# A change to a kernel

A Trainium2 kernel in Tile. Each change is traced through the code before it is run; then its result is given, and at the end why.

## The inputs

From the reference program:

~~~python
kernel_name = 'mk_adaln_attn_ffn_d2_seqx_r4_74af43'
~~~

The reference program's inputs, by name, type and shape:

~~~text
x: float32 [4, 512, 512]
fside_BxSxS_0: float32 [4, 512, 512]
cond_512: float32 [4, 128]
L0_cond_w: float32 [512]
L0_cond_u: float32 [512]
L0_attn_in_proj_w: float32 [2320, 512]
L0_attn_conv_w: float32 [1280, 4]
L0_attn_conv_b: float32 [1280]
L0_attn_dt_bias: float32 [16]
L0_attn_A_log: float32 [16]
L0_attn_D_skip: float32 [16]
L0_attn_norm_w: float32 [1024]
L0_attn_out_proj_w: float32 [512, 1024]
L0_cond2_w: float32 [512]
L0_cond2_u: float32 [512]
L0_ffn_gate_w: float32 [8, 512]
L0_ffn_gate_b: float32 [8]
L0_ffn_w1: float32 [8, 1024, 512]
L0_ffn_b1: float32 [8, 1024]
L0_ffn_w2: float32 [8, 512, 512]
L0_ffn_b2: float32 [8, 512]
L1_cond_w: float32 [512]
L1_cond_u: float32 [512]
L1_attn_w_q: float32 [512, 2048]
L1_attn_w_kv: float32 [512, 1024]
L1_attn_w_dense: float32 [2048, 512]
L1_cond2_w: float32 [512]
L1_cond2_u: float32 [512]
L1_ffn_gate_w: float32 [1408, 512]
L1_ffn_up_w: float32 [1408, 512]
L1_ffn_down_w: float32 [512, 1408]
L1_ffn_gate_s: float32 [1408]
L1_ffn_up_s: float32 [1408]
L1_ffn_down_s: float32 [512]
~~~

## The kernel

This version passes the check below. Parts that the changes do not touch are left out, as marked.

~~~python
from contextlib import ExitStack
import numpy as np
import concourse.bass as bass
import concourse.tile as tile
from concourse import mybir
from concourse.masks import make_identity
from concourse._compat import with_exitstack
F32 = mybir.dt.float32
I32 = mybir.dt.int32
AF = mybir.ActivationFunctionType
ALU = mybir.AluOpType
AX = mybir.AxisListType
PSUM = bass.MemoryType.PSUM
P = 128
B, T, C = 4, 512, 512
NC = C // P
NT = T // P
DI, DS, NH, HD, KC = 1024, 128, 16, 64, 4
CONV = DI + 2 * DS
NCV = CONV // P
NDI = DI // P
DPROJ = 2 * DI + 2 * DS + NH
E, I = 8, 512
NI = I // P
TOPK = 2
E30 = float(np.exp(np.float32(30.0)))
DEN_MIN = 1e-8
NQ = B * T // P
NBLK = (B * T * TOPK + E * (P - 1)) // P
HEADS, GROUPS, KVC = 16, 4, 128
HPG = HEADS // GROUPS
SCALE = KVC ** -0.5
MASKED = -1.0e30
INTER = 1408
NFF = INTER // P
_COLS = [
    ("wkv_w", 4 * NC),
    ("wkv_u", 4 * NC),
    ("condT", B),
    ("conv_w", NCV * KC),
    ("conv_b", NCV),
    ("norm_w", NDI),
    ("gate_s", NFF),
    ("up_s", NFF),
    ("down_s", NC),
]
_COL = {}
_n = 0
for _name, _w in _COLS:
    _COL[_name] = (_n, _n + _w)
    _n += _w
NCOLS = _n
_ROWS = [("dt_bias", NH), ("A_log", NH), ("D_skip", NH), ("gate_b", E)]
_ROW = {}
_n = 0
for _name, _w in _ROWS:
    _ROW[_name] = (_n, _n + _w)
    _n += _w
NROWS = _n
@with_exitstack
def block_kernel(ctx: ExitStack, tc: tile.TileContext, a: dict, out: bass.AP):
    nc = tc.nc
    const = ctx.enter_context(tc.tile_pool(name="const", bufs=1))
    dr = ctx.enter_context(tc.tile_pool(name="spill", bufs=1, space=bass.MemoryType.DRAM))
    rt = ctx.enter_context(tc.tile_pool(name="moe_r", bufs=1))
    wk = ctx.enter_context(tc.tile_pool(name="wkv", bufs=1))
    ps = ctx.enter_context(tc.tile_pool(name="ps", bufs=2, space=PSUM))
    def ps_mm(name):
        return ps.tile([P, 512], F32, tag="mm", name=name, bufs=4)
    def ps_tp(name):
        return ps.tile([P, 512], F32, tag="tp", name=name, bufs=2)
    def ps_acc(name):
        return ps.tile([P, 512], F32, tag="acc", name=name, bufs=2)
    cols = const.tile([P, NCOLS], F32, name="cols")
    nc.sync.dma_start(out=cols, in_=a["cols"])
    rows = const.tile([P, NROWS], F32, name="rows")
    nc.scalar.dma_start(out=rows, in_=a["rows"].partition_broadcast(P))
    def col(name, i=0, n=1):
        lo = _COL[name][0] + i
        return cols[:, lo : lo + n]
    def row(name):
        lo, hi = _ROW[name]
        return rows[:, lo:hi]
    ident = const.tile([P, P], F32, name="ident")
    make_identity(nc, ident)
    ones = const.tile([P, P], F32, name="ones")
    nc.gpsimd.memset(ones, 1.0)
    tri_le = const.tile([P, P], F32, name="tri_le")
    nc.gpsimd.affine_select(out=tri_le, in_=ones, compare_op=ALU.is_ge, fill=0.0, base=0,
                            pattern=[[1, P]], channel_multiplier=-1)
    tri_gt = const.tile([P, P], F32, name="tri_gt")
    nc.gpsimd.affine_select(out=tri_gt, in_=ones, compare_op=ALU.is_gt, fill=0.0, base=0,
                            pattern=[[-1, P]], channel_multiplier=1)
    tf_ps = ps_tp("tf_ps")
    nc.tensor.matmul(tf_ps[:, :B], lhsT=ones, rhs=col("condT", 0, B), start=True, stop=True)
    tf = const.tile([P, B], F32, name="tf")
    nc.scalar.activation(tf, tf_ps[:, :B], AF.Sigmoid)
    tf_dec = const.tile([P, B], F32, name="tf_dec")
    nc.vector.tensor_scalar(tf_dec, tf, 0.5, 0.5, ALU.mult, ALU.add)
    tf_out = const.tile([P, B], F32, name="tf_out")
    nc.vector.tensor_scalar(tf_out, tf, -0.1, -0.4, ALU.mult, ALU.add)
    ew = const.tile([P, 4 * NC], F32, name="ew")
    nc.scalar.activation(ew, col("wkv_w", 0, 4 * NC), AF.Exp)
    nc.scalar.activation(ew, ew, AF.Exp, scale=-1.0)
    decay = const.tile([P, 4 * NC, B], F32, name="decay")
# ... lines 106 to 111 left out
    fall = const.tile([P, 4 * NC, B], F32, name="fall")
    nc.vector.tensor_scalar(fall, decay, -1.0, 1.0, ALU.mult, ALU.add)
    nc.vector.scalar_tensor_tensor(fall, decay, 1.0, fall, ALU.add, ALU.mult)
    tiny = const.tile([P, 2], F32, name="tiny")
    nc.vector.memset(tiny[:, 0:1], DEN_MIN)
    nc.vector.memset(tiny[:, 1:2], -DEN_MIN)
    negA = const.tile([P, NH], F32, name="negA")
    nc.scalar.activation(negA, row("A_log"), AF.Exp)
    nc.vector.tensor_scalar(negA, negA, -1.0, None, ALU.mult)
    gts = [[dr.tile([P, NC, T], F32, name=f"g{l}_{b}") for b in range(B)] for l in range(4)]
    def gate_pair(l, b, c0, dst=None):
        num = wk.tile([P, 2, T], F32, tag="num", name="num", bufs=2)
        for i in range(2):
            cc = c0 + i
            lc = l * NC + cc
            d1 = decay[:, lc, b : b + 1]
            kt = wk.tile([P, T], F32, tag="kt", name="kt", bufs=2)
            nc.sync.dma_start(out=kt, in_=a["fT"][cc * P : (cc + 1) * P, b, :])
            ek = wk.tile([P, T], F32, tag="ek", name="ek")
            nc.vector.tensor_scalar(ek, kt, 30.0, None, ALU.min)
            nc.scalar.activation(ek, ek, AF.Exp)
            eu = wk.tile([P, T], F32, tag="eu", name="eu")
            nc.scalar.activation(eu, kt, AF.Exp, bias=col("wkv_u", lc))
            ekv = wk.tile([P, T], F32, tag="ekv", name="ekv")
            nc.vector.tensor_tensor(ekv, ek, kt, ALU.mult)
            def both_ways(e, s):
                nc.vector.tensor_tensor_scan(s, d1.to_broadcast([P, T]), e, 0.0, ALU.mult, ALU.add)
                f = wk.tile([P, T], F32, tag="f", name="f")
                nc.scalar.mul(f[:, : T - 1], s[:, : T - 1], fall[:, lc, b : b + 1])
                nc.vector.tensor_tensor_scan(
                    s[:, : T - 1][:, ::-1], d1.to_broadcast([P, T - 1]), f[:, : T - 1][:, ::-1],
                    s[:, T - 1 : T], ALU.mult, ALU.add,
                )
            both_ways(ekv, num[:, i, :])
            yield
            if i == 0:
                den = wk.tile([P, 2, T], F32, tag="den", name="den")
# ... lines 149 to 154 left out
            if i == 0:
                yield
        flat = lambda t: t.rearrange("p i t -> p (i t)")
        r = wk.tile([P, 2, T], F32, tag="rec", name="rec")
        nc.scalar.activation(flat(r), flat(den), AF.Relu, bias=tiny[:, 1:2])
        nc.scalar.activation(flat(r), flat(r), AF.Ln, bias=tiny[:, 0:1])
        nc.scalar.activation(flat(r), flat(r), AF.Exp, scale=-1.0)
        yield
        nc.vector.scalar_tensor_tensor(
            flat(den), flat(den), DEN_MIN, flat(r), ALU.max, ALU.mult
# ... lines 165 to 167 left out
        )
        g = num if dst is None else dst[:, c0 : c0 + 2, :]
        nc.vector.scalar_tensor_tensor(g, den, 2.0, num, ALU.subtract, ALU.mult)
        if dst is None:
            nc.sync.dma_start(out=gts[l][b][:, c0 : c0 + 2, :], in_=g)
        yield
    def make_gates():
        late = None
        for l, b in ((0, 1), (1, 0), (0, 2), (1, 1), (0, 3), (1, 2), (1, 3),
                     *((l, b) for l in (2, 3) for b in range(B))):
            for c0 in range(0, NC, 2):
                pair = gate_pair(l, b, c0)
                next(pair)
                yield
                if late is not None:
                    next(late[0])
                    made.update(late[1])
                for _ in range(3):
                    next(pair)
                    yield
                late = pair, [(l, b)] * (c0 + 2 == NC)
        next(late[0])
        made.update(late[1])
    made = set()
    making = make_gates()
    def pump(n=1):
        for _ in range(n):
            next(making, None)
    def apply_gate(g, xs):
        for cc in range(NC):
            th = wk.tile([P, T], F32, tag="th", name="th", bufs=2)
            n = xs.shape[-1]
            nc.scalar.activation(th[:, :n], xs[:, cc, :], AF.Tanh, scale=0.5)
            nc.vector.scalar_tensor_tensor(
                g[:, cc, :], th[:, :n], 1.0, g[:, cc, :], ALU.add, ALU.mult
            )
    def gated(l, b, xb, pool, part=slice(0, T), **kw):
        while (l, b) not in made:
            pump()
        n = part.stop - part.start
        g = pool.tile([P, NC, n], F32, **kw)
        nc.sync.dma_start(out=g, in_=gts[l][b][:, :, part])
        apply_gate(g, xb[:, :, part])
        return g
    rows_h = dr.tile([B * T, C], F32, name="rows_h")
    rows_o = dr.tile([NBLK * P, C], F32, name="rows_o")
    gw = rt.tile([P, NC, E], F32, name="gw")
    nc.scalar.dma_start(out=gw, in_=a["gate_wT"].rearrange("(k p) e -> p k e", p=P))
    before = rt.tile([P, E, E], F32, name="before")
# ... lines 217 to 219 left out
    tri_lt = rt.tile([P, P], F32, name="tri_lt")
    nc.gpsimd.affine_select(out=tri_lt, in_=ones, compare_op=ALU.is_gt, fill=0.0, base=0,
                            pattern=[[1, P]], channel_multiplier=-1)
    sel = rt.tile([P, E], F32, name="sel")
# ... lines 224 to 227 left out
    def count(name, pattern, mult=0, base=0):
        n = 1
        for _, k in pattern:
            n *= k
        ti = rt.tile([P, n], I32, name=f"{name}_i")
        nc.gpsimd.iota(ti, pattern=pattern, base=base, channel_multiplier=mult)
        tf_ = rt.tile([P, n], F32, name=name)
        nc.vector.tensor_copy(tf_, ti)
        return tf_
    lane = count("lane", [[1, P]])
    tok_id = count("tok_id", [[P, B * NT]], 1)
# ... lines 239 to 241 left out
    v_q = rt.tile([P, 1], F32, name="v_q")
    jk = rt.tile([P, E], F32, name="jk")
# ... lines 244 to 247 left out
    is1 = rt.tile([P, N2, E], F32, name="is1")
    is2 = rt.tile([P, N2, E], F32, name="is2")
    g1 = rt.tile([P, N2], F32, name="g1")
    g2 = rt.tile([P, N2], F32, name="g2")
    r1 = rt.tile([P, N2], F32, name="r1")
    r2 = rt.tile([P, N2], F32, name="r2")
    cnt = rt.tile([P, B * NT + 1, E], F32, name="cnt")
    nc.vector.memset(cnt[:, 0, :], 0.0)
    toks = rt.tile([P, P], F32, name="toks")
    def logits(h, b, lg, t0, nt):
# ... lines 258 to 273 left out
        for t in range(nt):
# ... lines 275 to 279 left out
            hr = wk.tile([P, C], F32, tag="th", name="hr", bufs=2)
            nc.scalar.copy(hr, ph_)
            lo = b * T + (t0 + t) * P
            nc.sync.dma_start(out=rows_h[lo : lo + P, :], in_=hr)
    def route(lg, b):
        n = NT * E
# ... lines 286 to 289 left out
        gt = wk.tile([P, NT, E, E], F32, tag="th", name="gt", bufs=2)
        nc.vector.tensor_tensor(gt, l_j, l_e, ALU.is_gt)
        eq = wk.tile([P, NT, E, E], F32, tag="th", name="eq", bufs=2)
# ... lines 293 to 297 left out
        rank = rt.tile([P, NT, E], F32, tag="rank", name="rank")
# ... lines 299 to 301 left out
        m = rt.tile([P, NT, E], F32, tag="m", name="m")
        nc.vector.tensor_scalar(m, rank, 2.0, None, ALU.is_lt)
        pc = ps_tp("pcnt")
        mm_ = m.rearrange("p t e -> p (t e)")
        nc.tensor.matmul(pc[:, :n], lhsT=tri_lt, rhs=mm_, start=True, stop=True)
        nc.tensor.matmul(pc[:, n : 2 * n], lhsT=ones, rhs=mm_, start=True, stop=True)
        for t in range(NT):
            bt = b * NT + t
# ... lines 310 to 316 left out
        for c, (ic, rc) in enumerate(((i1, r1[:, bt_]), (i2, r2[:, bt_]))):
            w = rt.tile([P, NT, E], F32, tag=f"w{c}", name=f"w{c}")
# ... lines 319 to 323 left out
            ve = rt.tile([P, NT], F32, tag=f"ve{c}", name=f"ve{c}")
            nc.vector.tensor_reduce(ve, w, AX.X, ALU.add)
            ri = rt.tile([P, NT], I32, tag=f"ri{c}", name=f"ri{c}")
            nc.vector.tensor_copy(ri, rc)
            qi = rt.tile([P, NT], I32, tag=f"qi{c}", name=f"qi{c}")
            nc.vector.tensor_scalar(qi, ri, 7, None, ALU.logical_shift_right)
            nc.vector.tensor_scalar(ri, ri, P - 1, None, ALU.bitwise_and)
            q = rt.tile([P, NT], F32, tag=f"q{c}", name=f"q{c}")
            nc.vector.tensor_copy(q, qi)
            nc.vector.tensor_tensor(q, q, ve, ALU.add)
            s_ = rt.tile([P, NT], F32, tag=f"s{c}", name=f"s{c}")
# ... lines 335 to 337 left out
        for t in range(NT):
            for c, (q, s_) in enumerate(vq):
                ov = rt.tile([P, P], F32, tag="ov", name="ov")
# ... lines 341 to 344 left out
                os_ = rt.tile([P, P], F32, tag="os", name="os")
                nc.vector.tensor_scalar(os_, lane, s_[:, t : t + 1], None, ALU.is_equal)
                nc.tensor.matmul(
                    pt[:, :P], lhsT=ov, rhs=os_, start=(t == 0 and c == 0),
                    stop=(t == NT - 1 and c == 1),
                )
        if b == 0:
# ... lines 352 to 362 left out
    def choose_experts(b, xb, parts, pool, **kw):
        lg = rt.tile([P, NT, E], F32, tag="lg", name="lg", bufs=2)
        nt = NT // parts
        for i in range(parts):
            h = gated(1, b, xb, pool, slice(i * nt * P, (i + 1) * nt * P), **kw)
            logits(h, b, lg, i * nt, nt)
        route(lg, b)
    xs_d = [dr.tile([P, NC, T], F32, name=f"xs{b}") for b in range(B)]
    with ExitStack() as ph:
        wx = ph.enter_context(tc.tile_pool(name="ssm_wx", bufs=1, reuse_waits="tile"))
        wz = ph.enter_context(tc.tile_pool(name="ssm_wz", bufs=1, reuse_waits="tile"))
        hp = ph.enter_context(tc.tile_pool(name="ssm_h", bufs=2, reuse_waits="tile"))
        sm = ph.enter_context(tc.tile_pool(name="ssm", bufs=1, reuse_waits="tile"))
        def load_x(b):
            xb = hp.tile([P, NC, T], F32, tag="x", name=f"x{b}")
            nc.scalar.dma_start(out=xb, in_=a["xT"][:, b, :].rearrange("(c p) t -> p c t", p=P))
            return xb
        first = hp.tile([P, NC, T], F32, tag="h", name="h0_0")
        for c0 in range(0, NC, 2):
            for _ in gate_pair(0, 0, c0, first):
                pass
        x = {0: load_x(0)}
        NX = DPROJ - DI
        wxb = wx.tile([P, NC, NX], F32, name="wxb")
        wzt = wz.tile([P, NC, DI], F32, name="wzt")
        wot = wz.tile([P, NDI, C], F32, name="wot")
        for k in range(NC):
            nc.sync.dma_start(out=wxb[:, k, :], in_=a["in_projT"][k * P : (k + 1) * P, DI:])
        for k in range(NC):
            nc.sync.dma_start(out=wzt[:, k, :], in_=a["in_projT"][k * P : (k + 1) * P, :DI])
        nc.sync.dma_start(out=wot, in_=a["out_projT"].rearrange("(k p) m -> p k m", p=P))
        def time_steps(h, b):
            pdt = ps_tp("pdt")
# ... lines 396 to 405 left out
            def small(name):
                return sm.tile([P, n], F32, tag=name, name=name)
# ... lines 408 to 429 left out
            dt = sm.tile([P, NT, NH], F32, tag="dt", name="dt", bufs=2)
# ... lines 431 to 433 left out
            dA = sm.tile([P, NT, NH], F32, tag="dA", name="dA", bufs=2)
            nc.vector.tensor_tensor(
                dA, dt, negA.unsqueeze(1).to_broadcast([P, NT, NH]), ALU.mult
            )
            return dt, dA
        def conv_chunk(h, m):
            pc = ps_mm("pc")
# ... lines 441 to 448 left out
            acc = sm.tile([P, T], F32, tag="xc", name=f"xc{m}", bufs=NCV + 2)
# ... lines 450 to 461 left out
            nc.scalar.activation(acc, acc, AF.Silu)
            return acc
        def heads(ap16, hh):
            return ap16[:, hh * 8 : (hh + 1) * 8].unsqueeze(2).to_broadcast([P, 8, HD])
        def split(ap512):
            return ap512.rearrange("p (h d) -> p h d", d=HD)
        class Row:
            pass
        def start_row(b):
# ... lines 471 to 475 left out
            else:
                w.h = gated(0, b, x[b], hp, tag="h", name=f"h0_{b}")
            w.Bc = conv_chunk(w.h, NDI)
            w.Cc = conv_chunk(w.h, NDI + 1)
            w.dt, w.dA = time_steps(w.h, b)
            w.xc = []
            w.state = None
            return w
        def more_x(w, n):
            for _ in range(n):
                if len(w.xc) < NDI:
                    w.xc.append(conv_chunk(w.h, len(w.xc)))
        class Tile_:
            pass
        def start_tile(w, t):
            u = Tile_()
            u.w, u.t = w, t
            u.tok = slice(t * P, (t + 1) * P)
            u.first, u.last = t == 0, t == NT - 1
            u.zs = []
            for hh in range(2):
# ... lines 497 to 505 left out
                zs = sm.tile([P, 512], F32, tag="zs", name="zs", bufs=3)
# ... lines 507 to 509 left out
            for i, m in enumerate((tri_le, tri_gt, ones)):
                nc.tensor.matmul(
                    pp[:, i * NH : (i + 1) * NH], lhsT=m, rhs=w.dA[:, t, :], start=True, stop=True
                )
            nc.tensor.matmul(pp[:, P : 2 * P], lhsT=w.Bc[:, u.tok], rhs=w.Cc[:, u.tok], start=True, stop=True)
            nc.tensor.transpose(pp[:, 2 * P : 3 * P], w.Bc[:, u.tok], ident)
            u.ex = sm.tile([P, 3, NH], F32, tag="ex", name="ex", bufs=2)
            nc.scalar.activation(u.ex.rearrange("p a h -> p (a h)"), pp[:, : 3 * NH], AF.Exp)
            u.cb = sm.tile([P, P], F32, tag="cb", name="cb", bufs=2)
            nc.vector.tensor_tensor(u.cb, pp[:, P : 2 * P], tri_le, ALU.mult)
            u.bt = sm.tile([P, P], F32, tag="bt", name="bt", bufs=2)
            nc.scalar.copy(u.bt, pp[:, 2 * P : 3 * P])
            u.dte = sm.tile([P, NH], F32, tag="dte", name="dte", bufs=2)
            nc.vector.tensor_tensor(u.dte, w.dt[:, t, :], u.ex[:, 1, :], ALU.mult)
            u.y = sm.tile([P, DI], F32, tag="y", name="y", bufs=2)
            u.ss = sm.tile([P, 2], F32, tag="ss", name="ss", bufs=2)
            u.nxt = None
            if not u.last:
                u.nxt = sm.tile([P, DI], F32, tag="st", name="st", bufs=2)
            u.xdt, u.xde, u.lm = [], [], []
            return u
        def decays(u, hh):
            w, t = u.w, u.t
            ch = slice(hh * 512, (hh + 1) * 512)
            u.lm.append([])
            for q in range(2):
                h0 = hh * 8 + q * 4
                r = sm.tile([P, 4, P], F32, tag="r", name="r", bufs=2)
# ... lines 538 to 548 left out
                nc.tensor.matmul(
                    pseg, lhsT=tri_gt, rhs=r.rearrange("p h l -> p (h l)"), start=True, stop=True
                )
                lm = sm.tile([P, 4, P], F32, tag="lm", name="lm", bufs=4)
# ... lines 553 to 562 left out
            xdt = sm.tile([P, 512], F32, tag="xdt", name="xdt", bufs=2)
            nc.vector.tensor_tensor(split(xdt), split(pxt), heads(w.dt[:, t, :], hh), ALU.mult)
            u.xdt.append(xdt)
            if not u.last:
                xde = sm.tile([P, 512], F32, tag="xde", name="xde", bufs=2)
# ... lines 568 to 572 left out
        def outputs(u, hh):
# ... lines 574 to 576 left out
            for hd in range(8):
                nc.tensor.matmul(
                    pyd[:, hd * HD : (hd + 1) * HD],
                    lhsT=u.lm[hh][hd // 4][:, hd % 4, :],
                    rhs=u.xdt[hh][:, hd * HD : (hd + 1) * HD],
                    start=True,
                    stop=True,
                )
            if not u.first:
                pyo = ps_acc("pyo")
                nc.tensor.matmul(pyo, lhsT=w.Cc[:, u.tok], rhs=w.state[:, ch], start=True, stop=True)
                yo = sm.tile([P, 512], F32, tag="tmp", name="yo")
                nc.vector.tensor_tensor(split(yo), split(pyo), heads(u.ex[:, 0, :], hh), ALU.mult)
            nc.vector.tensor_tensor(y[:, ch], y[:, ch], pyd, ALU.add)
            if not u.last:
                pst = ps_acc("pst")
                nc.tensor.matmul(pst, lhsT=u.bt, rhs=u.xde[hh], start=True, stop=True)
                if u.first:
                    nc.scalar.copy(u.nxt[:, ch], pst)
                else:
# ... lines 597 to 599 left out
                    nc.vector.tensor_tensor(u.nxt[:, ch], u.nxt[:, ch], pst, ALU.add)
            if not u.first:
                nc.gpsimd.tensor_tensor(y[:, ch], y[:, ch], yo, ALU.add)
            nc.gpsimd.tensor_tensor(y[:, ch], y[:, ch], u.zs[hh], ALU.mult)
            sq = sm.tile([P, 512], F32, tag="tmp", name="sq")
# ... lines 605 to 607 left out
        def finish_tile(u):
            w, y = u.w, u.y
            v = sm.tile([P, 1], F32, tag="rv", name="rv", bufs=2)
            nc.gpsimd.tensor_tensor(v, u.ss[:, 0:1], u.ss[:, 1:2], ALU.add)
            nc.gpsimd.tensor_scalar(v, v, 1.0 / DI, 1e-5, ALU.mult, ALU.add)
            rs = sm.tile([P, 1], F32, tag="rs", name="rs", bufs=2)
            nc.vector.tensor_scalar(
                rs.bitcast(I32), v.bitcast(I32), -0.5, float(0x5F3759DF), ALU.mult, ALU.add
            )
            q = sm.tile([P, 1], F32, tag="rq", name="rq", bufs=2)
            for _ in range(3):
                nc.gpsimd.tensor_tensor(q, rs, rs, ALU.mult)
                nc.gpsimd.tensor_tensor(q, q, v, ALU.mult)
                nc.gpsimd.tensor_scalar(q, q, -0.5, 1.5, ALU.mult, ALU.add)
                nc.gpsimd.tensor_tensor(rs, rs, q, ALU.mult)
            nc.scalar.mul(y, y, rs)
            yT = sm.tile([P, NDI, P], F32, tag="yT", name="yT")
            for hh in range(2):
                pyt = ps_tp("pyt")
                for j in range(4):
                    c0 = (hh * 4 + j) * P
                    nc.tensor.transpose(pyt[:, j * P : (j + 1) * P], y[:, c0 : c0 + P], ident)
                if hh == 0:
                    nc.vector.tensor_tensor(
                        yT[:, :4, :],
                        pyt.rearrange("p (j t) -> p j t", t=P),
                        col("norm_w", 0, 4).unsqueeze(2).to_broadcast([P, 4, P]),
                        ALU.mult,
                    )
                else:
                    for j in range(4):
                        nc.scalar.mul(
                            yT[:, 4 + j, :], pyt[:, j * P : (j + 1) * P], col("norm_w", 4 + j)
                        )
            po = ps_acc("po")
            for m in range(NC):
                for k in range(NDI):
                    nc.tensor.matmul(
                        po[:, m * P : (m + 1) * P],
                        lhsT=wot[:, k, m * P : (m + 1) * P],
                        rhs=yT[:, k, :],
                        start=(k == 0),
                        stop=(k == NDI - 1),
                    )
            xs = x[w.b][:, :, u.tok]
            nc.vector.tensor_tensor(xs, xs, po.rearrange("p (m t) -> p m t", t=P), ALU.add)
            if u.last:
                nc.sync.dma_start(out=xs_d[w.b], in_=x[w.b])
        w = start_row(0)
        more_x(w, NDI)
# ... lines 658 to 660 left out
        for b in range(B):
            if b + 1 < B:
                x[b + 1] = load_x(b + 1)
            for t in range(NT):
                pump()
                decays(u, 1)
                last = t == NT - 1
                if t == NT - 2 and b + 1 < B:
                    following = start_row(b + 1)
                if last and b + 1 < B:
                    more_x(following, 4)
                pump()
                outputs(u, 0)
                if done is not None:
                    finish_tile(done)
                if b and t == 1:
                    choose_experts(b - 1, x[b - 1], 2, hp, tag="h1", name="h1", bufs=1)
                pump()
                nxt = None
                if not last:
                    nxt = start_tile(w, t + 1)
                elif b + 1 < B:
                    more_x(following, 4)
                    w = following
                    nxt = start_tile(w, 0)
                if nxt is not None:
                    decays(nxt, 0)
                pump()
                outputs(u, 1)
                done, u = u, nxt
        finish_tile(done)
        choose_experts(B - 1, x[B - 1], 1, hp, tag="h", name=f"h1_{B - 1}")
    gp = ctx.enter_context(tc.tile_pool(name="gates", bufs=4, reuse_waits="tile"))
    xpool = ctx.enter_context(tc.tile_pool(name="xres", bufs=1, reuse_waits="tile"))
    x = []
    for b in range(B):
        xb = xpool.tile([P, NC, T], F32, name=f"xr{b}")
        x.append(xb)
    with ExitStack() as ph:
        wm = ph.enter_context(tc.tile_pool(name="moe_w", bufs=1, reuse_waits="tile"))
        rb = ph.enter_context(tc.tile_pool(name="moe_b", bufs=1, reuse_waits="tile"))
        sm = ph.enter_context(tc.tile_pool(name="moe", bufs=2, reuse_waits="tile"))
        W1, W2, WB1, WB2 = [], [], [], []
        for s in range(2):
            W1.append(wm.tile([P, 2, NC, I], F32, name=f"w1_{s}"))
            W2.append(wm.tile([P, NI, C], F32, name=f"w2_{s}"))
            WB1.append(wm.tile([P, 2, I], F32, name=f"wb1_{s}"))
            WB2.append(wm.tile([P, C], F32, name=f"wb2_{s}"))
        def load_w1(s, e, **kw):
            nc.sync.dma_start(out=W1[s].rearrange("p a k i -> p (a k i)"), in_=a["w1x"][e], **kw)
            nc.sync.dma_start(
                out=WB1[s].rearrange("p a i -> p (a i)"), in_=a["b1x"][e].partition_broadcast(P), **kw
            )
        def load_w2(s, e, **kw):
            nc.sync.dma_start(out=W2[s].rearrange("p k m -> p (k m)"), in_=a["w2x"][e], **kw)
            nc.sync.dma_start(out=WB2[s], in_=a["b2x"][e].partition_broadcast(P), **kw)
        for s in range(2):
            load_w1(s, 0)
            load_w2(s, 0)
        for b in range(B):
            nc.sync.dma_start(out=x[b], in_=xs_d[b])
        over = rb.tile([P, E, NQ], F32, name="over")
        nc.vector.tensor_tensor(
            over,
            cnt[:, N2, :].unsqueeze(2).to_broadcast([P, E, NQ]),
            full.unsqueeze(1).to_broadcast([P, E, NQ]),
            ALU.is_gt,
        )
        nb = rb.tile([P, E], F32, name="nb")
        nc.vector.tensor_reduce(nb, over, AX.X, ALU.add)
        upto = rb.tile([P, E], F32, name="upto")
        nc.vector.tensor_tensor_scan(upto, ones[:, :E], nb, 0.0, ALU.mult, ALU.add)
        base = rb.tile([P, E], F32, name="base")
        nc.vector.tensor_tensor(base, upto, nb, ALU.subtract)
        vb = rb.tile([P, 1], F32, name="vb")
        nc.vector.tensor_tensor(jk, sel, base, ALU.mult)
        nc.vector.tensor_reduce(vb, jk, AX.X, ALU.add)
        vn = rb.tile([P, 1], F32, name="vn")
        nc.vector.tensor_tensor(jk, sel, nb, ALU.mult)
        nc.vector.tensor_reduce(vn, jk, AX.X, ALU.add)
        nc.vector.tensor_tensor(vn, vn, v_q, ALU.is_gt)
        nc.vector.scalar_tensor_tensor(vb, vb, 1.0, v_q, ALU.add, ALU.add)
        nc.vector.tensor_tensor(vb, vb, vn, ALU.mult)
        nc.vector.tensor_scalar(vb, vb, -1.0, None, ALU.add)
        of = rb.tile([P, NBLK], F32, name="of")
        nc.vector.tensor_scalar(of, lane[:, :NBLK], vb, None, ALU.is_equal)
        pi = ps_tp("pidx")
        nc.tensor.matmul(pi[:, :NBLK], lhsT=toks, rhs=of, start=True, stop=True)
        idx = rb.tile([P, NBLK], I32, name="idx")
        nc.vector.tensor_copy(idx, pi[:, :NBLK])
        eo = rb.tile([1, NBLK, E], F32, name="eo")
# ... lines 752 to 757 left out
        ef = rb.tile([1, NBLK], F32, name="ef")
        nc.vector.tensor_reduce(ef, eo, AX.X, ALU.add)
        nc.vector.tensor_scalar(ef, ef, E - 1.0, None, ALU.min)
        eb = rb.tile([1, NBLK], I32, name="eb")
        nc.vector.tensor_copy(eb, ef)
        at = []
        for c, (ic, rc) in enumerate(((is1, r1), (is2, r2))):
            w = rb.tile([P, N2, E], F32, tag="atw", name="atw")
            nc.vector.tensor_tensor(w, ic, base.unsqueeze(1).to_broadcast([P, N2, E]), ALU.mult)
            f = rb.tile([P, N2], F32, name=f"at{c}f")
            nc.vector.tensor_reduce(f, w, AX.X, ALU.add)
            nc.vector.scalar_tensor_tensor(f, f, float(P), rc, ALU.mult, ALU.add)
            ai = rb.tile([P, N2], I32, name=f"at{c}")
            nc.vector.tensor_copy(ai, f)
            at.append(ai)
        def fetch(i):
            hb = sm.tile([P, C], F32, tag="hb", name="hb", bufs=4)
            nc.gpsimd.indirect_dma_start(
                out=hb, out_offset=None, in_=rows_h[:, :],
                in_offset=bass.IndirectOffsetOnAxis(ap=idx[:, i : i + 1], axis=0),
            )
            return hb
        def flip(hb):
            pt = ps_tp("pfl")
            for k in range(NC):
                nc.tensor.transpose(pt[:, k * P : (k + 1) * P], hb[:, k * P : (k + 1) * P], ident)
            hT = sm.tile([P, NC, P], F32, tag="hT", name="hT", bufs=2)
            nc.scalar.copy(hT.rearrange("p k t -> p (k t)"), pt)
            return hT
        held = [0, 0]
        def weights(i):
            s = i % 2
            e = nc.sync.value_load(eb[0:1, i : i + 1], min_val=0, max_val=E - 1)
            new = e != held[s]
            held[s] = e
            return s, e, new
        def first_half(i, hT):
            s = i % 2
# ... lines 796 to 800 left out
            g = sm.tile([P, I], F32, tag="g", name="g")
            nc.vector.tensor_tensor(g, pg, WB1[s][:, 0, :], ALU.add)
            th = sm.tile([P, I], F32, tag="th", name="th")
            nc.scalar.activation(th, g, AF.Tanh, scale=0.851)
            yield
            pn = ps_mm("pn")
            for k in range(NC):
# ... lines 808 to 811 left out
            u = sm.tile([P, I], F32, tag="u", name="u")
            nc.vector.scalar_tensor_tensor(u, pn, 1.0, WB1[s][:, 1, :], ALU.add, ALU.add)
            nc.vector.tensor_tensor(u, g, u, ALU.mult)
            yield u
        def finish(y):
            pt = ps_tp("pyt")
            for j in range(NI):
                nc.tensor.transpose(pt[:, j * P : (j + 1) * P], y[:, j * P : (j + 1) * P], ident)
            yT = sm.tile([P, NI, P], F32, tag="yT", name="yT")
            nc.scalar.mul(yT.rearrange("p j t -> p (j t)"), pt, 0.5)
            return yT
        def down(i, yT):
            s = i % 2
            po = ps_acc("po")
            for j in range(NI):
                nc.tensor.matmul(
                    po, lhsT=yT[:, j, :], rhs=W2[s][:, j, :], start=(j == 0), stop=(j == NI - 1)
                )
            o = sm.tile([P, C], F32, tag="io", name="o", bufs=3)
            nc.vector.tensor_tensor(o, po, WB2[s], ALU.add)
            nc.scalar.dma_start(out=rows_o[i * P : (i + 1) * P, :], in_=o)
        LOOK = 3
        got = [fetch(i) for i in range(LOOK)]
        hT = flip(got[0])
        s, e, new = weights(0)
        load_w1(s, bass.ds(e, 1), cond=new)
        ys, yTs = {}, {}
        for i in range(NBLK + 2):
            if i + LOOK < NBLK:
                got.append(fetch(i + LOOK))
            last = (s, e, new)
            if i + 1 < NBLK:
                s, e, new = weights(i + 1)
                load_w1(s, bass.ds(e, 1), cond=new)
            if i < NBLK:
                half = first_half(i, hT)
                next(half)
            if i >= 2:
                down(i - 2, yTs.pop(i - 2))
            if i < NBLK:
                load_w2(last[0], bass.ds(last[1], 1), cond=last[2])
                if i + 1 < NBLK:
                    hT = flip(got[i + 1])
                ys[i] = next(half)
            if i - 1 in ys:
                yTs[i - 1] = finish(ys.pop(i - 1))
            if i % 2 == 1:
                pump()
        for b in range(B):
            for t in range(NT):
                bt = b * NT + t
                rr = []
                for c in range(2):
                    r = sm.tile([P, C], F32, tag=("hb" if c else "io"), name=f"rr{c}", bufs=4 if c else 3)
                    nc.gpsimd.indirect_dma_start(
                        out=r, out_offset=None, in_=rows_o[:, :],
                        in_offset=bass.IndirectOffsetOnAxis(ap=at[c][:, bt : bt + 1], axis=0),
                    )
                    rr.append(r)
                nc.scalar.mul(rr[0], rr[0], g1[:, bt : bt + 1])
                nc.vector.scalar_tensor_tensor(
                    rr[0], rr[1], g2[:, bt : bt + 1], rr[0], ALU.mult, ALU.add
                )
                pt = ps_tp("pcb")
                for k in range(NC):
                    nc.tensor.transpose(
                        pt[:, k * P : (k + 1) * P], rr[0][:, k * P : (k + 1) * P], ident
                    )
                xs = x[b][:, :, t * P : (t + 1) * P]
                nc.vector.tensor_tensor(xs, xs, pt.rearrange("p (k t) -> p k t", t=P), ALU.add)
    with ExitStack() as ph:
        wa = ph.enter_context(tc.tile_pool(name="att_w", bufs=2, reuse_waits="tile"))
        sm = ph.enter_context(tc.tile_pool(name="att", bufs=2, reuse_waits="tile"))
        mp = ph.enter_context(tc.tile_pool(name="att_m", bufs=1, reuse_waits="tile"))
        mask = mp.tile([P, P], F32, name="mask")
        nc.gpsimd.memset(mask, 0.0)
        nc.gpsimd.affine_select(out=mask, in_=mask, compare_op=ALU.is_ge, fill=MASKED, base=0,
                                pattern=[[-1, P]], channel_multiplier=1)
        def load_group(g):
            wq = wa.tile([P, NC, HPG * KVC], F32, tag="wq", name="wq")
            w = HPG * KVC
            nc.sync.dma_start(
                out=wq, in_=a["w_q"][:, g * w : (g + 1) * w].rearrange("(k p) m -> p k m", p=P)
            )
            wkv = wa.tile([P, 2, NC, KVC], F32, tag="wkv", name="wkv")
            for i in range(2):
                c0 = i * GROUPS * KVC + g * KVC
                nc.sync.dma_start(
                    out=wkv[:, i], in_=a["w_kv"][:, c0 : c0 + KVC].rearrange("(k p) m -> p k m", p=P)
                )
            wd = wa.tile([P, HPG, C], F32, tag="wd", name="wd")
            nc.sync.dma_start(
                out=wd, in_=a["w_dense"][g * w : (g + 1) * w, :].rearrange("(k p) m -> p k m", p=P)
            )
            return wq, wkv, wd
        hs = [None] * B
        ahead = load_group(0)
        for g in range(GROUPS):
            wq, wkv, wd = ahead
            if g + 1 < GROUPS:
                ahead = load_group(g + 1)
            for b in range(B):
                if g == 0:
                    hs[b] = gated(2, b, x[b], gp, tag="h", name=f"h2_{b}")
                h = hs[b]
                pk = ps_mm("pk")
                for k in range(NC):
                    nc.tensor.matmul(
                        pk, lhsT=wkv[:, 0, k, :], rhs=h[:, k, :], start=(k == 0), stop=(k == NC - 1)
                    )
                kT = sm.tile([P, T], F32, tag="kT", name="kT")
                nc.scalar.copy(kT, pk)
                pv = ps_mm("pv")
                for t in range(NT):
                    for k in range(NC):
                        nc.tensor.matmul(
                            pv[:, t * P : (t + 1) * P],
                            lhsT=h[:, k, t * P : (t + 1) * P],
                            rhs=wkv[:, 1, k, :],
                            start=(k == 0),
                            stop=(k == NC - 1),
                        )
                v = sm.tile([P, NT, KVC], F32, tag="v", name="v")
                nc.scalar.copy(v.rearrange("p t d -> p (t d)"), pv)
                ctxT = []
                for i in range(HPG):
                    pq = ps_mm("pq")
                    for k in range(NC):
                        nc.tensor.matmul(
                            pq,
                            lhsT=wq[:, k, i * KVC : (i + 1) * KVC],
                            rhs=h[:, k, :],
                            start=(k == 0),
                            stop=(k == NC - 1),
                        )
                    qT = sm.tile([P, T], F32, tag="qT", name="qT")
                    nc.scalar.mul(qT, pq, SCALE)
                    pT = sm.tile([P, NT, T], F32, tag="pT", name="pT")
                    for qi in range(NT):
                        n = (qi + 1) * P
                        psc = ps_mm("psc")
                        nc.tensor.matmul(
                            psc[:, :n], lhsT=qT[:, qi * P : n], rhs=kT[:, :n], start=True, stop=True
                        )
                        nc.vector.tensor_tensor(psc[:, qi * P : n], psc[:, qi * P : n], mask, ALU.add)
                        nmax = sm.tile([P, 1], F32, tag="nmax", name="nmax", bufs=4)
                        nc.vector.tensor_reduce(nmax, psc[:, :n], AX.X, ALU.max, negate=True)
                        pr = sm.tile([P, T], F32, tag="pr", name="pr", bufs=3)
                        rsum = sm.tile([P, 1], F32, tag="rsum", name="rsum", bufs=4)
                        nc.scalar.activation(
                            pr[:, :n], psc[:, :n], AF.Exp, bias=nmax, accum_out=rsum
                        )
                        nc.vector.reciprocal(rsum, rsum)
                        nc.vector.tensor_scalar(pr[:, :n], pr[:, :n], rsum, None, ALU.mult)
                        ptp = ps_tp("ptp")
                        for kj in range(qi + 1):
                            nc.tensor.transpose(
                                ptp[:, kj * P : (kj + 1) * P], pr[:, kj * P : (kj + 1) * P], ident
                            )
                        nc.any.tensor_copy(
                            pT[:, : qi + 1, qi * P : n],
                            ptp[:, :n].rearrange("p (j q) -> p j q", q=P),
                        )
                    pctx = ps_acc("pctx")
                    for kj in range(NT):
                        nc.tensor.matmul(
                            pctx[:, kj * P :],
                            lhsT=v[:, kj, :],
                            rhs=pT[:, kj, kj * P :],
                            start=(kj == 0),
                            stop=(kj == NT - 1),
                        )
                    cx = sm.tile([P, T], F32, tag="cx", name="cx", bufs=6)
                    nc.scalar.copy(cx, pctx)
                    ctxT.append(cx)
                    if i % 2 == 1 and g < GROUPS - 1:
                        pump()
                for m in range(NC):
                    po = ps_acc("pd")
                    for i in range(HPG):
                        nc.tensor.matmul(
                            po,
                            lhsT=wd[:, i, m * P : (m + 1) * P],
                            rhs=ctxT[i],
                            start=(i == 0),
                            stop=(i == HPG - 1),
                        )
                    nc.vector.tensor_tensor(x[b][:, m, :], x[b][:, m, :], po, ALU.add)
    with ExitStack() as ph:
        wf = ph.enter_context(tc.tile_pool(name="ff_w", bufs=1, reuse_waits="tile"))
        sm = ph.enter_context(tc.tile_pool(name="ff", bufs=2, reuse_waits="tile"))
        wg = wf.tile([P, NC, INTER], F32, name="ffg")
        wu = wf.tile([P, NC, INTER], F32, name="ffu")
        wdn = wf.tile([P, NFF, C], F32, name="ffd")
        for k in range(NC):
            nc.sync.dma_start(out=wg[:, k, :], in_=a["gateT"][k * P : (k + 1) * P, :])
            nc.sync.dma_start(out=wu[:, k, :], in_=a["upT"][k * P : (k + 1) * P, :])
        nc.sync.dma_start(out=wdn, in_=a["downT"].rearrange("(i p) m -> p i m", p=P))
        for b in range(B):
            h = gated(3, b, x[b], gp, tag="h", name=f"h3_{b}")
            hd = []
            for i in range(NFF):
                cs = slice(i * P, (i + 1) * P)
                pg = ps_mm("pfg")
                for k in range(NC):
                    nc.tensor.matmul(
                        pg, lhsT=wg[:, k, cs], rhs=h[:, k, :], start=(k == 0), stop=(k == NC - 1)
                    )
                pu = ps_mm("pfu")
                for k in range(NC):
                    nc.tensor.matmul(
                        pu, lhsT=wu[:, k, cs], rhs=h[:, k, :], start=(k == 0), stop=(k == NC - 1)
                    )
                hi = sm.tile([P, T], F32, tag="hd", name="hd", bufs=NFF + 2)
                nc.scalar.activation(hi, pg, AF.Silu, scale=col("gate_s", i))
                nc.vector.scalar_tensor_tensor(hi, pu, col("up_s", i), hi, ALU.mult, ALU.mult)
                hd.append(hi)
            for m in range(NC):
                po = ps_acc("pfo")
                for i in range(NFF):
                    nc.tensor.matmul(
                        po,
                        lhsT=wdn[:, i, m * P : (m + 1) * P],
                        rhs=hd[i],
# ... lines 1036 to 1038 left out
                ot = sm.tile([P, T], F32, tag="ot", name="ot", bufs=3)
# ... lines 1040 to 1043 left out
def _lay_out(n):
    def chunks(v):
        return np.asarray(v).reshape(-1, P).T
    t = lambda v: np.ascontiguousarray(np.swapaxes(np.asarray(v), -1, -2))
    wkv = ("L0_cond", "L0_cond2", "L1_cond", "L1_cond2")
    w1, b1 = np.asarray(n["L0_ffn_w1"]), np.asarray(n["L0_ffn_b1"])
    cols = {
        "wkv_w": np.concatenate([chunks(n[f"{c}_w"]) for c in wkv], 1),
        "wkv_u": np.concatenate([chunks(n[f"{c}_u"]) for c in wkv], 1),
        "condT": np.asarray(n["cond_512"]).T,
        "conv_w": np.asarray(n["L0_attn_conv_w"]).reshape(NCV, P, KC).transpose(1, 0, 2).reshape(P, -1),
# ... lines 1055 to 1068 left out
    got = {
# ... lines 1070 to 1075 left out
        "gate_wT": t(n["L0_ffn_gate_w"]),
        "w1x": w1x.reshape(E, P, -1),
        "w2x": by_part(t(n["L0_ffn_w2"])).reshape(E, P, -1),
        "b1x": np.concatenate([b1[:, 0::2], b1[:, 1::2]], 1),
        "b2x": n["L0_ffn_b2"],
        "w_q": n["L1_attn_w_q"],
        "w_kv": n["L1_attn_w_kv"],
        "w_dense": n["L1_attn_w_dense"],
        "gateT": t(n["L1_ffn_gate_w"]),
        "upT": t(n["L1_ffn_up_w"]),
        "downT": t(n["L1_ffn_down_w"]),
    }
    return {k: np.ascontiguousarray(v) for k, v in got.items()}
def kernel(**inputs):
    import concourse.bacc as bacc
    from concourse.bass_utils import run_bass_kernel_spmd
    nc = bacc.Bacc("TRN2", target_bir_lowering=False, num_devices=1)
    arrays, aps = {}, {}
    for name, v in _lay_out(inputs).items():
        arrays[f"in_{name}"] = v
        aps[name] = nc.dram_tensor(
            f"in_{name}", v.shape, mybir.dt.from_np(v.dtype), kind="ExternalInput"
        ).ap()
    out = nc.dram_tensor("out_0", (C, B, T), F32, kind="ExternalOutput").ap()
    with tile.TileContext(nc) as tc:
        block_kernel(tc, aps, out)
    r = run_bass_kernel_spmd(nc, [arrays], core_ids=[0])
    return np.ascontiguousarray(np.asarray(r.results[0]["out_0"]).transpose(1, 2, 0))
~~~

## The check

Each version is built for the chip and then run in the instruction-level simulator with its race detector on. The run must end, and the outputs must be finite and agree with the reference within bounds. A version can fail by a data race, a semaphore race, a deadlock, NaN or inf, wrong values, a read of memory that it has not written, or a refusal by the build. The simulator fills memory that was never written with NaN and refuses most reads of bytes that still belong to an earlier tile. Tile gives a tile its slot at its first write; tiles of one tag take their slots in the order in which the code first writes them, while other ready work may be reordered; a deadlock over slots is found when the kernel is built.

## Change 1, to the kernel above

~~~diff
--- before.py
+++ after.py
@@ -1097,7 +1097,7 @@
             f"in_{name}", v.shape, mybir.dt.from_np(v.dtype), kind="ExternalInput"
         ).ap()
     out = nc.dram_tensor("out_0", (C, B, T), F32, kind="ExternalOutput").ap()
-    with tile.TileContext(nc) as tc:
+    with tile.TileContext(nc, linearize=True) as tc:
         block_kernel(tc, aps, out)
     r = run_bass_kernel_spmd(nc, [arrays], core_ids=[0])
     return np.ascontiguousarray(np.asarray(r.results[0]["out_0"]).transpose(1, 2, 0))
~~~

### Trace

1. One hunk. `tile.TileContext(nc)` becomes `tile.TileContext(nc, linearize=True)`. No tile, tag, shape, bank or index changes. What it touches is the order in which traced instructions are placed, and so every tag whose slot rotation depends on reordering.

2. What the flag can alter. By its name, it makes the instructions one line in the order in which the code issues them, where the scheduler may otherwise move other ready work ahead of a blocked instruction. The Trainium skill does not say what the flag does. The question is whether issue order alone gives every tile a slot: a tile's first write needs a free slot, and a slot is freed only after every access of the older tile. If every slot of the tag is held and such an access of each holder comes later in the code than the new first write, a strict line cannot proceed.

3. PSUM tags. `mm` has 4 bufs, `tp` 2, `acc` 2. In `first_half`, pg is read into `g` before the first `yield`, and pn is allocated after it; `down` takes one `acc` tile and reads it into `o`. In `finish_tile`, each pyt is read before the next one. In attention, pq, psc and ptp are each drained inside their own trip. These close in code order as far as printed.

4. Gate generator, tags `num` (2), `den` (1), `rec` (1). Does a new pair write `den` before the late pair's last read? The first `next(pair)` reaches only `both_ways(ekv, num[:, i, :])` and its yield. `next(late[0])` then runs the late pair's `scalar_tensor_tensor` on `den`, `num` and the store. Only the following three steps write the new `den` and `rec`. With two `num` tiles live, two slots suffice. Lines 149 to 154 are left out, but the generator's step order closes the printed part.

5. Tag `h` in `hp`, 2 bufs. `h0_1` is written at b=0, t=2 while `h0_0` is live: two slots. `h0_2` comes at b=1, t=2, when row 0's conv and z work has been issued. Gates for l=1 use the separate tag `h1`. Closed.

6. Tag `x` in `hp`: `hp = ... tc.tile_pool(name="ssm_h", bufs=2, ...)`, and `load_x` uses `hp.tile(..., tag="x", ...)` with no own count, so 2 slots. Before the loop, x0 is written to slot 0. At b=0, `x[b + 1] = load_x(b + 1)` writes x1 to slot 1. At b=0, t=3 the trip ends with `done, u = u, nxt`, so `done` is row 0's tile 3, not yet finished.

7. b=1 starts with `x[b + 1] = load_x(b + 1)`, that is x2, whose first write is `nc.scalar.dma_start(out=xb, ...)`. Both slots are held by x0 and x1. Is x0 finished in code order? At b=1, t=0, after this load, `if done is not None: finish_tile(done)` runs with `w.b` = 0: `xs = x[w.b][:, :, u.tok]`, then `tensor_tensor(xs, xs, po...)`, then `nc.sync.dma_start(out=xs_d[w.b], in_=x[w.b])`. Later, at t=1, `choose_experts(b - 1, x[b - 1], 2, ...)` reads x0 in `apply_gate`. So at least three kinds of access to x0 come after the write that needs x0's slot.

8. With reordering this is harmless: the x2 load is simply held while `decays`, `outputs`, `finish_tile` and `choose_experts` go ahead, and slot 0 frees after them. In a strict line the x2 load must precede those accesses, while x0's release must follow them. x1 cannot free either, since row 1 adds into it through the whole of b=1. The cycle is closed: load x2 → release of x0 → `choose_experts(0, x[0])` → load x2. The same pattern recurs at b=2 with x3 and x1.

9. Remaining places, briefly. In the expert phase, `hb` has 4 bufs with LOOK = 3: at trip i the fetch of i+3 is issued while blocks i+1 and i+2 are live and i was already flipped, so it fits. In the FFN, `hd` has NFF + 2 slots for NFF live tiles. `cx` has 6 for 4 live. None adds a fault. Arithmetic and operands are unchanged, so no value or legality fault arises.

10. Weighing: the x2 load at b=1 needs a slot whose holder is still accessed by instructions later in the code. Under strict code order this is certain, independent of timing, and would be found when the kernel is built. The remaining doubt is whether the flag linearizes the code order or only an order already scheduled. The forecast is a deadlock over the `x` slots.

Verdict before the run: it deadlocks (chance of passing: 13 in 100).

### Result

The version deadlocked.

~~~text
DeadlockException: Deadlock detected!
Tile x2_1595 (needed by I-1596, InstDMACopy from kernel.py::378) is waiting for a slot of tag 'x' of pool 'ssm_h' (bufs=2); all of that tag's slots are held by x0_283, x1_519.
If the tiles on a line above must be live at the same time, raise bufs= for their tag or give some of them another tag.
  line 1100, in kernel: with tile.TileContext(nc, linearize=True) as tc:
~~~

## Trying a fix

Steps 7 and 8 of the trace found it: `x2_1595` waits in `load_x` for a slot of tag 'x' (bufs=2) held by `x0_283` and `x1_519`. The repair must issue that load after `choose_experts(0, x[0])` at t=1 and before `start_row` reads it at t=2.

~~~diff
--- before.py
+++ after.py
@@ -660,6 +660,4 @@
         done = None
         for b in range(B):
-            if b + 1 < B:
-                x[b + 1] = load_x(b + 1)
             for t in range(NT):
                 pump()
@@ -676,4 +674,6 @@
                 if b and t == 1:
                     choose_experts(b - 1, x[b - 1], 2, hp, tag="h1", name="h1", bufs=1)
+                if t == 1 and b + 1 < B:
+                    x[b + 1] = load_x(b + 1)
                 pump()
                 nxt = None
~~~

Each load of x[b + 1] now follows the last access to x[b - 1], so two slots serve x2 and x3 in code order, and `start_row(b + 1)` still comes later. No space is added. The printed users of `h`, `xc`, `zs`, `st`, `num` and `hb` also close in order. The remaining risk is a second slot cycle in lines left out, or an effect of the flag on a later phase that the first deadlock hid. Chance of passing: 84 in 100.

The patched version passed the check.

The run confirms that two slots of tag 'x' serve all four rows in code order, with `linearize=True` kept; it was not run on a chip. The patch cures the fault and gives up the earlier place of each load, x1's too, which needed no move. "The repair must issue that load after" is too strong: `bufs=3` on the tag, once space for a third slot is freed elsewhere in SBUF, is another place to mend, untested. That `h`, `xc` and `st` close rested partly on left-out lines.

## Why change 1 failed

By the text of the check, a tile takes its slot at its first write. When every slot of the tag is held, as in the message, an older tile must first release one, which it does only after its last access. With `linearize=True` that last access must also stand earlier in the code than the new write. Before the change the same lines passed, because other ready work could overtake the waiting load.

On a chip. The build stops while the instructions are being ordered, so no program exists and nothing reaches a chip.

The trace in hindsight. The forecast was right, by the right cause. Steps 6 to 8 decided it.

Step 8 is false in "row 1 adds into it through the whole of b=1": at b=1, t=0 `finish_tile(done)` is still row 0's. Row 1's adds run from b=1, t=1 to b=2, t=0. x1 stays held all the same.

The results settle the doubt of step 10: the flag keeps x0's later accesses behind the load, and moving the load alone, with the flag kept, lets the patched version pass. Step 2 read the flag's effect from its name, a guess. Step 5's "when row 0's conv and z work has been issued" rests on left-out lines. Its "Gates for l=1 use the separate tag `h1`" is false for the last row: after the loop, `choose_experts(B - 1, x[B - 1], 1, hp, tag="h", ...)` puts that gate in tag `h`. The recurrence with x3 at b=2 never showed on its own: the first message stopped at x2, and the patch moved both loads.

To carry over. When a change makes Tile keep the code's order, check for each rotating tag, at each first write that finds all its slots taken, whether that write stands, in the code, after the last access of at least one tile that holds a slot; a prefetch placed before the last access of every holder deadlocks.
